# A change to a kernel

A Trainium2 kernel in raw Bass. Each change is traced through the code before it is run; then its result is given, and at the end why.

## The inputs

From the reference program:

~~~python
kernel_name = 'mk_cond_resid_d4_seqx_r8_5e7a43'
~~~

The reference program's inputs, by name, type and shape:

~~~text
x: float32 [64, 32, 512]
itok_Bx16_0_63: int32 [64, 16]
itok_B_207_1644: int32 [64]
itok_B_6_15: int32 [64]
itok_B_3_7: int32 [64]
itok_B_0_23: int32 [64]
L0_cond_Wq: float32 [4096, 512]
L0_cond_Wk: float32 [1024, 512]
L0_cond_Wv: float32 [1024, 512]
L0_cond_Wo: float32 [512, 4096]
L0_cond_q_norm_w: float32 [128]
L0_cond_k_norm_w: float32 [128]
L0_cond_k_cache: float32 [64, 32, 8, 128]
L0_cond_v_cache: float32 [64, 32, 8, 128]
L1_cond_base_weight: float32 [512, 512]
L1_cond_base_bias: float32 [512]
L1_cond_lora_A_w: float32 [32, 16, 512]
L1_cond_lora_B_w: float32 [32, 512, 16]
L2_cond_A: float32 [8, 512, 16]
L2_cond_B: float32 [8, 16, 512]
L3_cond_W: float32 [512, 512]
L3_cond_b: float32 [512]
L3_cond_lora_As: float32 [32, 512, 16]
L3_cond_lora_Bs: float32 [32, 16, 512]
~~~

## The kernel

This version passes the check below. Parts that the changes do not touch are left out, as marked.

~~~python
from contextlib import ExitStack
import numpy as np
import concourse.bass as bass
from concourse import mybir
F32 = mybir.dt.float32
F32R = mybir.dt.float32r
I32 = mybir.dt.int32
ALU = mybir.AluOpType
ACT = mybir.ActivationFunctionType
P = 128
BATCH, SEQ, HID = 64, 32, 512
D, HQ, HK = 128, 32, 8
REP = HQ // HK
PAGES, PSIZE, NPP = 64, 32, 16
CACHED = NPP * PSIZE
KEYS = CACHED + SEQ
TOKENS = BATCH * SEQ
TILES = TOKENS // P
BPT = P // SEQ
KT = HID // P
CH = 512
HPC = CH // D
V_CHUNKS = HK * D // CH
K_CHUNKS = HK * D // CH
Q_CHUNKS = HQ * D // CH
THETA, EPS = 10000.0, 1e-6
SCALE = 1.0 / float(np.sqrt(D))
MASKED = 1e30
RANK = 16
LORA_SCALE = 2.0
PI_BELOW = float(np.nextafter(np.float32(np.pi), np.float32(0)))
# ... lines 32 to 34 left out
ANGLE_STEPS = 9
TABLE_STEPS = 20
def wait(eng, sem, count):
    if isinstance(count, int) and count <= 0:
        return
    eng.wait_ge(sem, count)
def wait_all(eng, passed, *waits):
    for sem, count in waits:
        wait(eng, sem, count)
    eng.sem_inc(passed, 1)
def build_identity(eng, ident, ready):
    eng.memset(ident[:, :], 0.0).then_inc(ready, 1)
    eng.wait_ge(ready, 1)
    eng.affine_select(out=ident[:, :], in_=ident[:, :], compare_op=ALU.not_equal, fill=1.0,
                      base=0, pattern=[[-1, P]], channel_multiplier=1).then_inc(ready, 1)
def project(nc, ps, a, scratch):
    with ExitStack() as ctx:
        def sb(name, shape, dt=F32):
            return ctx.enter_context(nc.sbuf_tensor("p_" + name, shape, dt))
        def sem(name):
            return ctx.enter_context(nc.semaphore("p_" + name))
# ... lines 56 to 83 left out
        vout = sb("vout", [P, 2, CH])
        kout = sb("kout", [P, 2, BPT, HPC, SEQ])
        qout_h = sb("qout_h", [P, 2, BPT, HPC, SEQ], F32R)
        qout_l = sb("qout_l", [P, 2, BPT, HPC, SEQ], F32R)
        consts_loaded = sem("consts_loaded")
        x_loaded = sem("x_loaded")
# ... lines 90 to 114 left out
        PAIR = 2 * TILES
        V_UNITS = V_CHUNKS * TILES
        K_UNITS = K_CHUNKS * TILES
        PAIRS = (V_CHUNKS + K_CHUNKS + Q_CHUNKS) // 2
        N_ROT = (PAIRS - 1) * PAIR
        LAG = 2
        block = ctx.enter_context(nc.Block())
        def over_pairs(eng, body):
            for pair in range(3):
                body(pair, pair)
            with eng.Fori(3, PAIRS) as pair:
                body(pair, 3)
        def rot_kind(pair_kind, n):
            kind = pair_kind + (n // PAIR)
            return None if kind < 1 else "k" if kind == 1 else "q"
        @block.sync
        def _(sp):
            def load_w(chunk, par):
                wait(sp, w_lo_ready, KT * (chunk - 1))
                sp.dma_start(wraw[:, par, :, :], a["w_all"][chunk] if isinstance(chunk, int)
                             else a["w_all"][bass.ds(chunk, 1), :, :, :].rearrange("a p k n -> p (a k) n"))\
                  .then_inc(w_loaded[par], 16)
            load_w(0, 0)
            for quarter in range(4):
                wait(sp, x_lo_ready, quarter)
                sp.dma_start(xstage[:, :, :], a["xT"][:, quarter, :, :]).then_inc(x_loaded, 16)
                if quarter == 0:
                    load_w(1, 1)
            def store(pair, n, kind):
                r = PAIR * (pair - 1) + n
                par, t, c = n % 2, n % TILES, (n % PAIR) // TILES
                seqs = slice(BPT * t, BPT * t + BPT)
                if kind == "k":
                    wait(sp, k_copied, r + 1)
                    dst = scratch["k"][seqs, :, HPC * c:HPC * c + HPC, :]
                    sp.dma_start(dst.rearrange("b d h s -> d b (h s)"),
                                 kout[:, par, :, :, :].rearrange("d b h s -> d b (h s)")).then_inc(stored[par], 16)
                    return
                head = (2 * (pair - 2) + n // TILES) * HPC
                if not isinstance(head, int):
                    head = sp.snap(head)
                for name, src, done in (("qh", qout_h, q_hi_copied), ("ql", qout_l, q_lo_copied)):
                    wait(sp, done, r - K_UNITS + 1)
                    dst = scratch[name][seqs, :, bass.ds(head, HPC), :]
                    sp.dma_start(dst.rearrange("b d h s -> d b (h s)"),
                                 src[:, par, :, :, :].bitcast(F32).rearrange("d b h s -> d b (h s)"))\
                      .then_inc(stored[par], 16)
            def body(pair, kind):
                for n in range(PAIR):
                    t, c = n % TILES, n // TILES
                    if t == 0 and kind * 2 + c >= 1:
                        chunk = 2 * pair + c + 1
                        if not isinstance(pair, int):
                            chunk = sp.snap(chunk)
                        load_w(chunk, (c + 1) % 2)
                    if kind == 0:
                        wait(sp, v_copied, n + 1)
                        sp.dma_start(scratch["v"][P * t:P * t + P, CH * c:CH * c + CH], vout[:, n % 2, :])\
                          .then_inc(v_stored[n % 2], 16)
                    m = n - LAG
                    if rot_kind(kind, m):
                        store(pair, m, rot_kind(kind, m))
            over_pairs(sp, body)
            for m in range(-LAG, 0):
                store(PAIRS, m, "q")
            for par in range(2):
                sp.wait_ge(v_stored[par], 16 * V_UNITS // 2)
                sp.wait_ge(stored[par], 16 * K_UNITS // 2 + 32 * (N_ROT - K_UNITS) // 2)
            sp.wait_ge(w_loaded[0], 16 * (PAIRS + 1))
        @block.gpsimd
        def _(pool):
            pool.dma_start(pos_i[:, :], a["seqlen_by_tile"]).then_inc(consts_loaded, 16)
            pool.dma_start(row_in_seq[:, :], a["row_in_seq"]).then_inc(consts_loaded, 16)
            pool.dma_start(inv_freq[:, :], a["inv_freq"]).then_inc(consts_loaded, 16)
            pool.dma_start(norm_w[:, 0, :], a["k_norm"]).then_inc(consts_loaded, 16)
            pool.dma_start(norm_w[:, 1, :], a["q_norm"]).then_inc(consts_loaded, 16)
            build_identity(pool, ident, ident_ready)
            pool.memset(minus_half[:, :], -0.5).then_inc(pool_step, 1)
            def body(pair, kind):
                if kind == 0:
                    return
                side = 0 if kind == 1 else 1
                for n in range(PAIR):
                    r, par, t = PAIR * (pair - 1) + n, n % 2, n % TILES
                    wait(pool, proj_ready, r + 1)
                    wait(pool, rotated_ready, r - 1)
                    if kind == 1 and n == 0:
                        pool.wait_ge(table_step, TABLE_STEPS)
                    swapped = proj[:, par, :, :].rearrange("p h (a c) -> p h a c", a=2)[:, :, ::-1, :]
                    pool.tensor_tensor(by_sin[:, par, :, :].rearrange("p h (a c) -> p h a c", a=2), swapped,
                                       sin_w[:, side, t:t + 1, :].rearrange("p o (a c) -> p o a c", a=2)
                                       .to_broadcast([P, HPC, 2, D // 2]), ALU.mult).then_inc(by_sin_ready, 1)
                    pool.wait_ge(table_step, TABLE_STEPS)
                    pool.wait_ge(ss_ready, r + 1)
                    pool.tensor_scalar(mean_sq[:, par, :], ss[:, par, :], 1.0 / D, EPS, ALU.mult, ALU.add)\
                        .then_inc(pool_step, 1)
                    pool.wait_ge(pool_step, r + 2)
                    wait(pool, normed_ready, r - 1)
                    pool.tensor_tensor(rinv[:, par, :], mean_sq[:, par, :], minus_half[:, :], ALU.pow)\
                        .then_inc(rinv_ready, 1)
            over_pairs(pool, body)
        @block.scalar
        def _(act):
            def split_next(pair, n):
                t, c = n % TILES, n // TILES
                if t % 3 == 0 and 3 <= t <= 12:
                    kt, par = t // 3 - 1, (c + 1) % 2
                    act.wait_ge(w_loaded[par], 16 * (pair + 1 + c))
                    wait(act, mm_done, PAIR * pair + TILES * c)
                    act.copy(wh[:, par, kt, :], wraw[:, par, kt, :]).then_inc(w_hi_ready, 1)
            act.wait_ge(w_loaded[0], 16)
            for kt in range(KT):
                act.copy(wh[:, 0, kt, :], wraw[:, 0, kt, :]).then_inc(w_hi_ready, 1)
            for quarter in range(4):
                act.wait_ge(x_loaded, 16 * (quarter + 1))
                act.copy(xh[:, quarter, :, :], xstage[:, :, :]).then_inc(x_hi_ready, 1)
            def sines():
                act.wait_ge(table_step, ANGLE_STEPS)
                act.activation(sine[:, :, :], angle[:, :, :], ACT.Sin).then_inc(sines_ready, 1)
                act.activation(cosine, angle[:, :, :], ACT.Sin, scale=0.5).then_inc(sines_ready, 1)
            def turned_out(pair, n, kind):
                r, par = PAIR * (pair - 1) + n, n % 2
                src = ps[:, 4 + par, :].rearrange("d (h b s) -> d b h s", h=HPC, b=BPT)
                act.wait_ge(turned, r + 1)
                if kind == "k":
                    wait(act, stored[par], 16 * ((r // 2)))
                    act.copy(kout[:, par, :, :, :], src).then_inc(k_copied, 1)
                else:
                    before = 16 * (K_UNITS // 2) + 32 * (PAIR // 2) * (pair - 2) + 32 * (n // 2)
                    wait(act, stored[par], before)
                    act.copy(qout_h[:, par, :, :, :], src).then_inc(q_hi_copied, 1)
            def body(pair, kind):
                for n in range(PAIR):
                    g, par = PAIR * pair + n, n % 2
                    if kind == 0:
                        act.wait_ge(mm_done, g + 1)
                        wait(act, v_stored[par], 16 * (n // 2))
                        act.copy(vout[:, par, :], ps[:, n % 4, :]).then_inc(v_copied, 1)
                        if n == TILES - 2:
                            sines()
                    else:
                        r = PAIR * (pair - 1) + n
                        act.wait_ge(mm_done, g + 1)
                        wait(act, rotated_ready, r - 1)
                        act.copy(proj[:, par, :, :], ps[:, n % 4, :].rearrange("p (h d) -> p h d", h=HPC))\
                           .then_inc(proj_ready, 1)
                        wait(act, ss_ready, r - 1)
                        wait(act, rinv_ready, r - 1)
                        for h in range(HPC):
                            last = act.activation(square[:, par, h, :], ps[:, n % 4, D * h:D * h + D], ACT.Square,
                                                  accum_out=ss[:, par, h:h + 1])
                        last.then_inc(ss_ready, 1)
                    m = n - LAG
                    if rot_kind(kind, m):
                        turned_out(pair, m, rot_kind(kind, m))
                    split_next(pair, n)
            over_pairs(act, body)
            for m in range(-LAG, 0):
                turned_out(PAIRS, m, "q")
        @block.vector
        def _(dve):
            def split_next(pair, n):
                t, c = n % TILES, n // TILES
                if t % 3 == 0 and 3 <= t <= 12:
                    kt, par = t // 3 - 1, (c + 1) % 2
                    dve.wait_ge(w_hi_ready, KT * (2 * pair + c + 1) + kt + 1)
                    dve.tensor_tensor(wl[:, par, kt, :], wraw[:, par, kt, :], wh[:, par, kt, :].bitcast(F32),
                                      ALU.subtract).then_inc(w_lo_ready, 1)
# ... lines 283 to 291 left out
            def step(instruction):
                nonlocal done
                instruction.then_inc(table_step, 1)
                done += 1
                dve.wait_ge(table_step, done)
# ... lines 297 to 316 left out
            step(dve.tensor_scalar(norm_w[:, 1, :], norm_w[:, 1, :], -SCALE, None, ALU.mult))
            half = D // 2
            for side in range(2):
                for lo, hi in ((0, half), (half, D)):
                    w_here = norm_w[:, side, lo:hi].unsqueeze(1).to_broadcast([P, TILES, half])
                    step(dve.tensor_tensor(cos_w[:, side, :, lo:hi], cosine, w_here, ALU.mult))
                first = norm_w[:, side, 0:half].unsqueeze(1).to_broadcast([P, TILES, half])
                second = norm_w[:, side, half:D].unsqueeze(1).to_broadcast([P, TILES, half])
                step(dve.tensor_tensor(sin_w[:, side, :, half:D], sine[:, :, :], first, ALU.mult))
                step(dve.scalar_tensor_tensor(out=sin_w[:, side, :, 0:half], in0=sine[:, :, :], scalar=-1.0,
                                              in1=second, op0=ALU.mult, op1=ALU.mult))
            assert done == TABLE_STEPS, done
            def lo_out(pair, n, kind):
                if kind == "k":
                    return
                r, par = PAIR * (pair - 1) + n, n % 2
                src = ps[:, 4 + par, :].rearrange("d (h b s) -> d b h s", h=HPC, b=BPT)
                wait(dve, q_hi_copied, r - K_UNITS + 1)
                dve.tensor_tensor(qout_l[:, par, :, :, :], src, qout_h[:, par, :, :, :].bitcast(F32), ALU.subtract)\
                   .then_inc(q_lo_copied, 1)
            def body(pair, kind):
# ... lines 338 to 363 left out
        def _(pe):
            pe.wait_ge(ident_ready, 2)
            def turn(pair, n, kind):
                r, par = PAIR * (pair - 1) + n, n % 2
                pe.wait_ge(normed_ready, r + 1)
                if isinstance(r, int) and r < K_UNITS + 2:
                    wait(pe, k_copied, r - 1)
                else:
                    wait(pe, q_lo_copied, r - K_UNITS - 1)
                for h in range(HPC):
                    last = pe.transpose(ps[:, 4 + par, P * h:P * h + P], normed[:, par, h, :], ident[:, :])
                last.then_inc(turned, 1)
            def body(pair, kind):
                for n in range(PAIR):
                    g, t, c = PAIR * pair + n, n % TILES, n // TILES
                    if t == 0:
                        pe.wait_ge(w_lo_ready, KT * (2 * pair + c + 1))
                    if kind == 0 and c == 0 and t % 4 == 0:
                        pe.wait_ge(x_lo_ready, t // 4 + 1)
                    if kind == 0 or (kind == 1 and n < 4):
                        wait(pe, v_copied, g - 3)
                    else:
                        wait(pe, ss_ready, g - V_UNITS - 3)
                    cols = slice(P * (t % 4), P * (t % 4) + P)
                    for kt in range(KT):
                        for x_part, w_part in ((xh, wh), (xl, wh), (xh, wl)):
                            last = pe.matmul(ps[:, n % 4, :], x_part[:, t // 4, kt, cols], w_part[:, c, kt, :],
                                             start=(kt == 0 and x_part is xh and w_part is wh),
                                             stop=(kt == KT - 1 and w_part is wl))
                    last.then_inc(mm_done, 1)
                    m = n - LAG
                    if rot_kind(kind, m):
                        turn(pair, m, rot_kind(kind, m))
            over_pairs(pe, body)
            for m in range(-LAG, 0):
                turn(PAIRS, m, "q")
def attend(nc, ps, a, scratch):
    with ExitStack() as ctx:
        def sb(name, shape, dt=F32):
            return ctx.enter_context(nc.sbuf_tensor("a_" + name, shape, dt))
        def sem(name):
            return ctx.enter_context(nc.semaphore("a_" + name))
        RING = 4
        KEY_TILES = CACHED // P + 1
        HALF_HEADS = HK // 2
        HALF = HALF_HEADS * D
        GATHERS = KEY_TILES - 1
        V_LOADS = GATHERS + HALF_HEADS
        SLOTS = 4
        HALF_KEYS = KEYS // 2
        SETUP_STEPS = 3
        OUT_BANK = 6
        def turn_bank(n, new=False):
            return 4 + (n + n // HALF_HEADS + new) % 2
        CACHE_PARTS = 4
        kcache = sb("kcache", [P, PAGES, HK, PSIZE])
        kraw = sb("kraw", [P, 2, NPP + 1, HK, PSIZE])
        khi = sb("khi", [P, RING, KEYS], F32R)
        klo = sb("klo", [P, RING, KEYS], F32R)
        qhi = sb("qhi", [P, 2, HQ * SEQ], F32R)
        qlo = sb("qlo", [P, 2, HQ * SEQ], F32R)
        v = sb("v", [P, 2, KEY_TILES, HALF])
        key_pos = sb("key_pos", [P, KEYS])
        mask = sb("mask", [P, 2, KEYS])
        seqlen_i = sb("seqlen_i", [P, BATCH], I32)
        seqlen = sb("seqlen", [P, BATCH])
        page_of_row = sb("page_of_row", [P, BATCH * GATHERS], I32)
        half_row = sb("half_row", [P, 2])
        vrow = sb("vrow", [P, 2, BATCH * GATHERS], I32)
        vrow_now = sb("vrow_now", [P, 2, 2, GATHERS], I32)
        scores = sb("scores", [P, 2, KEYS])
        nmax = sb("nmax", [P, 2])
        probs = sb("probs", [P, SLOTS, KEYS])
        probs_new = sb("probs_new", [P, 2, HALF_HEADS, SEQ])
        sums = sb("sums", [P, 4])
        rsum = sb("rsum", [P, 4])
        probsT = sb("probsT", [P, 2, GATHERS, P])
        probsT_new = sb("probsT_new", [P, 2, P])
        oT = sb("oT", [P, 2, HK, REP * SEQ])
        ident = sb("ident", [P, P])
        consts_loaded = sem("consts_loaded")
        kcache_loaded = sem("kcache_loaded")
        kraw_loaded = [sem("kraw_loaded0"), sem("kraw_loaded1")]
        q_loaded = [sem("q_loaded0"), sem("q_loaded1")]
        v_loaded = [sem("v_loaded0"), sem("v_loaded1")]
        o_stored = [sem("o_stored0"), sem("o_stored1")]
        pool_passed = sem("pool_passed")
        dve_passed = sem("dve_passed")
        ident_ready = sem("ident_ready")
        key_pos_ready = sem("key_pos_ready")
        zeroed = sem("zeroed")
        setup_done = sem("setup_done")
        vrow_now_ready = sem("vrow_now_ready")
        mask_ready = sem("mask_ready")
        k_hi_ready = sem("k_hi_ready")
        k_lo_ready = sem("k_lo_ready")
        qk_done = sem("qk_done")
        scores_masked = sem("scores_masked")
        probs_ready = sem("probs_ready")
        probs_turned = sem("probs_turned")
        probsT_ready = sem("probsT_ready")
        new_turned = sem("new_turned")
        probsT_new_ready = sem("probsT_new_ready")
        pv_done = sem("pv_done")
        group_done = sem("group_done")
        rsum_ready = sem("rsum_ready")
        probs_scaled = sem("probs_scaled")
        new_scaled = sem("new_scaled")
        oT_ready = sem("oT_ready")
        PAIR = 2 * HK
        UNITS = BATCH * HK
        block = ctx.enter_context(nc.Block())
        def over_units(eng, step, lag):
            for n in range(PAIR):
                step(0, n)
            with eng.Fori(1, BATCH // 2) as i:
                for n in range(PAIR):
                    step(i, n)
            for n in range(lag):
                step(BATCH // 2, n)
        def there(i, n, total=UNITS):
            return not isinstance(i, int) or 0 <= PAIR * i + n < total
        @block.sync
        def _(sp):
            page = [sp.alloc_register(f"page{j}") for j in range(NPP)]
            def load_keys(b, par, source):
                sp.load(page, a["block_table"][bass.ds(b, 1), :])
                wait(sp, k_lo_ready, HK * (b - 1))
                for j in range(NPP):
                    at = sp.snap(page[j], min_val=0, max_val=PAGES - 1)
                    sp.dma_start(kraw[:, par, j, :, :], source[:, bass.ds(at, 1), :, :])\
                      .then_inc(kraw_loaded[par], 16)
                sp.dma_start(kraw[:, par, NPP, :, :], scratch["k"][bass.ds(b, 1), :, :, :]
                             .rearrange("o d h s -> d (o h) s")).then_inc(kraw_loaded[par], 16)
            def load_q(b, par):
                wait(sp, qk_done, HK * (b - 1))
                for dst, name in ((qhi, "qh"), (qlo, "ql")):
                    sp.dma_start(dst[:, par, :].bitcast(F32), scratch[name][bass.ds(b, 1), :, :, :]
                                 .rearrange("o d h s -> d (o h s)")).then_inc(q_loaded[par], 16)
            def store(b, par):
                sp.wait_ge(oT_ready, 2 * (b + 1))
                sp.dma_start(scratch["o"][bass.ds(b, 1), :, :, :].rearrange("o d h s -> d (o h s)"),
                             oT[:, par, :, :].rearrange("d h q -> d (h q)")).then_inc(o_stored[par], 16)
            def sequence(b, par):
                if not (isinstance(b, int) and b in (0, BATCH - 1)):
                    load_keys(b + 1, 1 - par, kcache)
                    load_q(b + 1, 1 - par)
                if not (isinstance(b, int) and b == 0):
                    store(b - 1, 1 - par)
            for b in range(2):
                load_keys(b, b, a["k_cacheT"])
                load_q(b, b)
            for part in range(CACHE_PARTS):
                pages = slice(PAGES // CACHE_PARTS * part, PAGES // CACHE_PARTS * (part + 1))
                sp.dma_start(kcache[:, pages, :, :], a["k_cacheT"][:, pages, :, :]).then_inc(kcache_loaded, 16)
            sp.wait_ge(kcache_loaded, 16 * CACHE_PARTS)
            sequence(0, 0)
            sequence(1, 1)
            with sp.Fori(1, BATCH // 2 - 1) as i:
                for par in range(2):
                    sequence(sp.snap(2 * i + par), par)
            sequence(BATCH - 2, 0)
            sequence(BATCH - 1, 1)
            store(BATCH - 1, 1)
            for par in range(2):
                sp.wait_ge(o_stored[par], 16 * BATCH // 2)
        @block.gpsimd
        def _(pool):
            pool.dma_start(seqlen_i[:, :], a["seqlen_all"]).then_inc(consts_loaded, 16)
            pool.dma_start(page_of_row[:, :], a["page_of_row"]).then_inc(consts_loaded, 16)
            pool.dma_start(half_row[:, :], a["half_row"]).then_inc(consts_loaded, 16)
            build_identity(pool, ident, ident_ready)
            pool.iota(key_pos[:, 0:CACHED], pattern=[[1, CACHED]], base=0, channel_multiplier=0,
                      allow_small_or_imprecise_dtypes=True).then_inc(key_pos_ready, 1)
            pool.memset(key_pos[:, CACHED:KEYS], -1.0).then_inc(key_pos_ready, 1)
            pool.wait_ge(setup_done, SETUP_STEPS)
            def gather(b, par):
                for half in range(2):
                    wait(pool, v_loaded[half], 16 * V_LOADS * (b - 1))
                pool.tensor_copy(vrow_now[:, par, :, :], vrow[:, :, bass.ds(GATHERS * b, GATHERS)])\
                    .then_inc(vrow_now_ready, 1)
                wait_all(pool, pool_passed, (vrow_now_ready, b + 1))
                for half in range(2):
                    wait_all(pool, pool_passed, (group_done, 2 * (b - 1) + half + 1))
                    for h in range(HALF_HEADS):
                        cols = slice(D * h, D * h + D)
                        pool.dma_start(v[SEQ * h:SEQ * h + SEQ, half, GATHERS, cols],
                                       scratch["v"][bass.ds(SEQ * b, SEQ), HALF * half + D * h:HALF * half + D * h + D])\
                            .then_inc(v_loaded[half], 16)
                    for j in range(GATHERS):
                        pool.indirect_dma_start(
                            v[:, half, j, :], None, a["v_rows"],
                            bass.IndirectOffsetOnAxis(ap=vrow_now[:, par, half, j:j + 1], axis=0))\
                            .then_inc(v_loaded[half], 16)
            pool.wait_ge(zeroed, 1)
            gather(0, 0)
            gather(1, 1)
            with pool.Fori(1, BATCH // 2) as i:
                for par in range(2):
                    gather(pool.snap(2 * i + par), par)
        @block.scalar
        def _(act):
            def split_high(i, n):
                u, par = PAIR * i + n, n // HK
                if n % HK == 0:
                    act.wait_ge(kraw_loaded[par], 16 * (NPP + 1) * (i + 1))
                wait(act, qk_done, u - RING + 1)
                act.copy(khi[:, n % RING, :].rearrange("d (j s) -> d j s", s=PSIZE), kraw[:, par, :, n % HK, :])\
                   .then_inc(k_hi_ready, 1)
            def exponentials(i, n):
                u, par = PAIR * i + n, n % 2
                act.wait_ge(scores_masked, u + 1)
                wait(act, probs_turned, u - SLOTS + 1)
                wait(act, new_scaled, u - SLOTS + 1)
                wait(act, rsum_ready, u - 3)
                act.activation(probs[:, n % SLOTS, :], scores[:, par, :], ACT.Exp, bias=nmax[:, par:par + 1],
                               scale=-1.0, accum_out=sums[:, n % 4:n % 4 + 1]).then_inc(probs_ready, 1)
            def turned_out(i, n):
                u, par = PAIR * i + n, n % 2
                act.wait_ge(probs_turned, u + 1)
                wait(act, pv_done, u - 1)
                act.copy(probsT[:, par, :, :].rearrange("k j q -> k (j q)"), ps[:, turn_bank(n), :])\
                   .then_inc(probsT_ready, 1)
                if n % HALF_HEADS == HALF_HEADS - 1:
                    group, g_par = (PAIR // HALF_HEADS) * i + n // HALF_HEADS, (n // HALF_HEADS) % 2
                    act.wait_ge(new_turned, group + 1)
                    wait(act, group_done, group - 1)
                    act.copy(probsT_new[:, g_par, :], ps[:, turn_bank(n, True), 0:P]).then_inc(probsT_new_ready, 1)
            def step(i, n):
                if there(i, n - 5):
                    turned_out(i, n - 5)
                if there(i, n - 3):
                    exponentials(i, n - 3)
                if there(i, n):
                    split_high(i, n)
            over_units(act, step, 5)
        @block.vector
        def _(dve):
            dve.memset(v[:, :, GATHERS, :], 0.0).then_inc(zeroed, 1)
            dve.wait_ge(consts_loaded, 48)
            dve.tensor_copy(seqlen[:, :], seqlen_i[:, :]).then_inc(setup_done, 1)
            for half in range(2):
                dve.tensor_scalar(vrow[:, half, :], page_of_row[:, :], float(2 * PSIZE), half_row[:, half:half + 1],
                                  ALU.mult, ALU.add).then_inc(setup_done, 1)
            dve.wait_ge(setup_done, SETUP_STEPS)
            dve.wait_ge(key_pos_ready, 2)
            def make_mask(i, n):
                b, par = 2 * i + n // HK, n // HK
                dve.tensor_scalar(mask[:, par, :], key_pos[:, :], seqlen[:, bass.ds(b, 1)], MASKED,
                                  ALU.is_ge, ALU.mult).then_inc(mask_ready, 1)
            def split_low(i, n):
                u, par = PAIR * i + n, (n // HK) % 2
                dve.wait_ge(k_hi_ready, u + 1)
                dve.tensor_tensor(klo[:, n % RING, :].rearrange("d (j s) -> d j s", s=PSIZE),
                                  kraw[:, par, :, n % HK, :],
                                  khi[:, n % RING, :].bitcast(F32).rearrange("d (j s) -> d j s", s=PSIZE),
                                  ALU.subtract).then_inc(k_lo_ready, 1)
            def mask_scores(i, n):
                u, par = PAIR * i + n, n % 2
                wait_all(dve, dve_passed, (qk_done, u + 1), (mask_ready, 2 * i + n // HK + 1),
                         (probs_ready, u - 1))
                dve.tensor_tensor_reduce(scores[:, par, :].rearrange("q (a k) -> q a k", a=2),
                                         ps[:, 2 * par:2 * par + 2, 0:HALF_KEYS],
                                         mask[:, (n // HK) % 2, :].rearrange("q (a k) -> q a k", a=2),
                                         1.0, 0.0 + 3e38, ALU.add, ALU.min, nmax[:, par:par + 1])\
                   .then_inc(scores_masked, 1)
            def invert_sum(i, n):
                u = PAIR * i + n
                dve.wait_ge(probs_ready, u + 1)
                dve.reciprocal(rsum[:, n % 4:n % 4 + 1], sums[:, n % 4:n % 4 + 1]).then_inc(rsum_ready, 1)
            def scale(i, n):
                u = PAIR * i + n
                dve.wait_ge(rsum_ready, u + 1)
                dve.tensor_scalar(probs[:, n % SLOTS, 0:CACHED], probs[:, n % SLOTS, 0:CACHED],
                                  rsum[:, n % 4:n % 4 + 1], None, ALU.mult).then_inc(probs_scaled, 1)
                group, place = (PAIR // HALF_HEADS) * i + n // HALF_HEADS, n % HALF_HEADS
                if place == 0:
                    wait(dve, new_turned, group - 1)
                dve.tensor_scalar(probs_new[:, (n // HALF_HEADS) % 2, place, :], probs[:, n % SLOTS, CACHED:KEYS],
                                  rsum[:, n % 4:n % 4 + 1], None, ALU.mult).then_inc(new_scaled, 1)
            def group_out(i, n):
                group, b_par = (PAIR // HALF_HEADS) * i + n // HALF_HEADS, (n // HK) % 2
                half = (n % HK) // HALF_HEADS
                if half == 0:
                    wait(dve, o_stored[b_par], 16 * (i + n // PAIR))
                dve.wait_ge(group_done, group + 1)
                dve.tensor_copy(oT[:, b_par, HALF_HEADS * half:HALF_HEADS * (half + 1), :].rearrange("d h q -> d (h q)"),
                                ps[:, OUT_BANK + half, :]).then_inc(oT_ready, 1)
            def step(i, n):
                if there(i, n) and n % HK == 0:
                    make_mask(i, n)
                if there(i, n - 4):
                    invert_sum(i, n - 4)
                if there(i, n - 3):
                    mask_scores(i, n - 3)
                if there(i, n - 4):
                    scale(i, n - 4)
                if there(i, n - 1):
                    split_low(i, n - 1)
                if there(i, n - 6) and (n - 6) % HALF_HEADS == HALF_HEADS - 1:
                    group_out(i, n - 6)
            over_units(dve, step, 6)
        @block.tensor
        def _(pe):
            pe.wait_ge(ident_ready, 2)
            def score(i, n):
                u, par, b_par, h = PAIR * i + n, n % 2, n // HK, n % HK
                if h == 0:
                    pe.wait_ge(q_loaded[b_par], 32 * (i + 1))
                pe.wait_ge(k_lo_ready, u + 1)
                wait(pe, scores_masked, u - 1)
                q_cols = slice(P * h, P * h + P)
                for part in range(2):
                    keys = slice(HALF_KEYS * part, HALF_KEYS * part + HALF_KEYS)
                    out = ps[:, 2 * par + part, 0:HALF_KEYS]
                    pe.matmul(out, qhi[:, b_par, q_cols], khi[:, n % RING, keys], start=True, stop=False)
                    pe.matmul(out, qhi[:, b_par, q_cols], klo[:, n % RING, keys], start=False, stop=False)
                    last = pe.matmul(out, qlo[:, b_par, q_cols], khi[:, n % RING, keys], start=False, stop=True)
                last.then_inc(qk_done, 1)
            def turn_probs(i, n):
                u, par = PAIR * i + n, n % 2
                pe.wait_ge(probs_scaled, u + 1)
                group, place = (PAIR // HALF_HEADS) * i + n // HALF_HEADS, n % HALF_HEADS
                if place == 1:
                    wait(pe, probsT_new_ready, group)
                else:
                    wait(pe, probsT_ready, u if place == 0 else u - 1)
                for j in range(GATHERS):
                    last = pe.transpose(ps[:, turn_bank(n), P * j:P * j + P], probs[:, n % SLOTS, P * j:P * j + P],
                                        ident[:, :])
                last.then_inc(probs_turned, 1)
                if place == HALF_HEADS - 1:
                    pe.wait_ge(new_scaled, u + 1)
                    wait(pe, probsT_ready, u)
                    pe.transpose(ps[:, turn_bank(n, True), 0:P], probs_new[:, (n // HALF_HEADS) % 2, :, :]
                                 .rearrange("q h s -> q (h s)"), ident[:, :]).then_inc(new_turned, 1)
            def weigh(i, n):
                u, par, half = PAIR * i + n, n % 2, (n % HK) // HALF_HEADS
                group, place = (PAIR // HALF_HEADS) * i + n // HALF_HEADS, n % HALF_HEADS
                if place == 0:
                    pe.wait_ge(v_loaded[half], 16 * V_LOADS * (2 * i + n // HK + 1))
                    wait(pe, oT_ready, group - 1)
                pe.wait_ge(probsT_ready, u + 1)
                for j in range(GATHERS):
                    last = pe.matmul(ps[:, OUT_BANK + half, P * place:P * place + P],
                                     v[:, half, j, D * place:D * place + D], probsT[:, par, j, :],
                                     start=(place == 0 and j == 0), stop=False)
                last.then_inc(pv_done, 1)
                if place == HALF_HEADS - 1:
                    pe.wait_ge(probsT_new_ready, group + 1)
                    for h in range(HALF_HEADS):
                        last = pe.matmul(ps[:, OUT_BANK + half, P * h:P * h + P],
                                         v[:, half, GATHERS, D * h:D * h + D], probsT_new[:, half, :],
                                         start=False, stop=(h == HALF_HEADS - 1))
                    last.then_inc(group_done, 1)
            def step(i, n):
                if there(i, n):
                    score(i, n)
                if there(i, n - 2):
                    turn_probs(i, n - 2)
                if there(i, n - 3):
                    weigh(i, n - 3)
            over_units(pe, step, 3)
def finish(nc, ps, a, scratch, out):
    with ExitStack() as ctx:
        def sb(name, shape, dt=F32):
            return ctx.enter_context(nc.sbuf_tensor("f_" + name, shape, dt))
        def sem(name):
            return ctx.enter_context(nc.semaphore("f_" + name))
        QUARTER = HQ // 8
        CHUNKS = HQ // QUARTER
        G = BPT * RANK
        STAGES = 4
        stage = sb("stage", [P, STAGES, HID])
        woh = sb("woh", [P, HQ, HID], F32R)
        wol = sb("wol", [P, HQ, HID], F32R)
        bwh = sb("bwh", [P, 2, KT, HID], F32R)
        bwl = sb("bwl", [P, 2, KT, HID], F32R)
        o_raw = sb("o_raw", [P, 2, BPT, QUARTER, SEQ])
        oh = sb("oh", [P, 2, QUARTER, P], F32R)
        ol = sb("ol", [P, 2, QUARTER, P], F32R)
        x_in = sb("x_in", [P, HID])
        x_now = sb("x_now", [P, 2, HID])
        xT = sb("xT", [P, KT, P])
        xTh = sb("xTh", [P, KT, P], F32R)
        xTl = sb("xTl", [P, KT, P], F32R)
        down = sb("down", [G, 3, HID])
        downT = sb("downT", [P, KT, G])
        up = sb("up", [P, 3, HID])
        hidden = sb("hidden", [P, P])
        own = sb("own", [G, P])
        ident = sb("ident", [P, P])
        adapter = sb("adapter", [G, 3, TILES], I32)
        rank_row = sb("rank_row", [G, 1])
        row = sb("row", [G, 3, TILES], I32)
        row_now = sb("row_now", [G, 2, 3], I32)
# ... lines 760 to 764 left out
        zeroed = sem("zeroed")
        pool_passed = sem("pool_passed")
        pe_passed = sem("pe_passed")
        ident_ready = sem("ident_ready")
# ... lines 769 to 789 left out
        PIECES = HQ + 2 * KT
        PIECES_PER_CHUNK = PIECES // CHUNKS
        def piece(p, high):
            if p < HQ:
                return (woh if high else wol)[:, p, :]
            return (bwh if high else bwl)[:, (p - HQ) // KT, p % KT, :]
        def pieces_of(t, c):
            return range(PIECES_PER_CHUNK * c, PIECES_PER_CHUNK * (c + 1)) if is_number(t, 0) else ()
        TURN_SLOT = {0: 0, 2: 1, 5: 2}
        HIDDEN_SLOT = {1: 0, 3: 1, 6: 2}
        END_SLOT = {1: 0, 4: 1, 6: 2}
        HAS_BASE = {0: 0, 2: 1}
        block = ctx.enter_context(nc.Block())
        def over_tiles(eng, tile):
            tile(0, 0)
            tile(1, 1)
            with eng.Fori(1, TILES // 2 - 1) as i:
                for par in range(2):
                    tile(eng.snap(2 * i + par), par)
            tile(TILES - 2, 0)
            tile(TILES - 1, 1)
        def is_number(t, number):
            return isinstance(t, int) and t == number
        def o_chunk(t, c):
            return scratch["o"][bass.ds(BPT * t, BPT), :, QUARTER * c:QUARTER * c + QUARTER, :]\
                .rearrange("b d h s -> d b (h s)")
        def as_loaded(buffer, par):
            return buffer[:, par, :, :, :].rearrange("d b h s -> d b (h s)")
        @block.sync
        def _(sp):
            for c in range(2):
                sp.dma_start(as_loaded(o_raw, c), o_chunk(0, c)).then_inc(o_loaded[c], 16)
            def tile(t, par):
                for c in range(CHUNKS):
                    for p in pieces_of(t, c):
                        wait(sp, w_lo_ready, p - STAGES + 1)
                        src = a["woT"][:, p, :] if p < HQ else a["baseT"][:, (p - HQ) // KT, p % KT, :]
                        sp.dma_start(stage[:, p % STAGES, :], src).then_inc(stage_loaded[p % STAGES], 16)
                    if not (is_number(t, TILES - 1) and c + 2 >= CHUNKS):
                        sp.wait_ge(o_lo_ready, CHUNKS * t + c + 1)
                        ahead = (t, c + 2) if c + 2 < CHUNKS else (t + 1, c + 2 - CHUNKS)
                        sp.dma_start(as_loaded(o_raw, c % 2), o_chunk(*ahead)).then_inc(o_loaded[c % 2], 16)
                    if c == 3:
                        wait(sp, x1_ready, t)
                        sp.dma_start(x_in[:, :], a["x"][bass.ds(P * t, P), :]).then_inc(x_loaded, 16)
                if is_number(t, 0):
                    sp.wait_ge(zeroed, 4)
                    for layer, name in ((0, "bias1"), (2, "bias3")):
                        sp.dma_start(up[G:G + 1, layer, :], a[name]).then_inc(bias_loaded, 16)
                else:
                    put(t - 1)
            def put(t):
                sp.wait_ge(x_ready, 3 * (t + 1))
                sp.dma_start(out[bass.ds(P * t, P), :], x_now[:, 1, :]).then_inc(out_stored, 16)
            over_tiles(sp, tile)
            put(TILES - 1)
            sp.wait_ge(out_stored, 16 * TILES)
        @block.gpsimd
        def _(pool):
            pool.dma_start(adapter[:, :, :], a["adapter_by_tile"]).then_inc(consts_loaded, 16)
            pool.dma_start(rank_row[:, :], a["rank_row"]).then_inc(consts_loaded, 16)
            pool.dma_start(own[:, :], a["own"]).then_inc(own_ready, 16)
            build_identity(pool, ident, ident_ready)
            pool.wait_ge(row_ready, 1)
            def gather(t, par):
                for layer in range(3):
                    wait(pool, adapters_loaded[layer], 32 * (t - 1))
                pool.tensor_copy(row_now[:, par, :], row[:, :, bass.ds(t, 1)].rearrange("g l o -> g (l o)"))\
                    .then_inc(row_now_ready, 1)
                wait_all(pool, pool_passed, (row_now_ready, t + 1))
                for layer in range(3):
                    wait_all(pool, pool_passed, (layer_done, 3 * (t - 1) + layer + 1))
                    for dst, name in ((down, "down"), (up, "up")):
                        pool.indirect_dma_start(
                            dst[0:G, layer, :], None, a[f"{name}{layer + 1}"],
                            bass.IndirectOffsetOnAxis(ap=row_now[:, par, layer:layer + 1], axis=0))\
                            .then_inc(adapters_loaded[layer], 16)
            over_tiles(pool, gather)
        @block.scalar
        def _(act):
            def split_high(t, c):
                n, par = CHUNKS * t + c, c % 2
                act.wait_ge(o_loaded[par], 16 * (CHUNKS // 2 * t + c // 2 + 1))
                wait(act, o_used, n - 1)
                act.copy(oh[:, par, :, :].rearrange("d h (b s) -> d h b s", b=BPT),
                         o_raw[:, par, :, :, :].rearrange("d b h s -> d h b s")).then_inc(o_hi_ready, 1)
            def chain(t, c):
                if c in TURN_SLOT:
                    k = 3 * t + TURN_SLOT[c]
                    turned = ps[:, 2, :].rearrange("i (k r) -> i k r", k=KT)
                    act.wait_ge(x_turned, k + 1)
                    wait(act, layer_done, k)
                    if TURN_SLOT[c] in HAS_BASE:
                        act.copy(xTh[:, :, :], turned).then_inc(xTh_ready, 1)
                    act.copy(xT[:, :, :], turned).then_inc(xT_ready, 1)
                    act.wait_ge(down_turned, k + 1)
                    act.copy(downT[:, :, :], ps[:, 3, 0:KT * G].rearrange("i (k g) -> i k g", k=KT))\
                       .then_inc(downT_ready, 1)
            def tile(t, par):
                for c in range(CHUNKS):
                    for p in pieces_of(t, c):
                        act.wait_ge(stage_loaded[p % STAGES], 16 * (p // STAGES + 1))
                        act.copy(piece(p, True), stage[:, p % STAGES, :]).then_inc(w_hi_ready, 1)
                    if c + 1 < CHUNKS:
                        split_high(t, c + 1)
                    elif not is_number(t, TILES - 1):
                        split_high(t + 1, 0)
                    if not is_number(t, 0):
                        chain(t - 1, c)
            split_high(0, 0)
            over_tiles(act, tile)
            for c in range(CHUNKS):
                chain(TILES - 1, c)
        @block.vector
        def _(dve):
# ... lines 905 to 913 left out
            def split_low(t, c):
                n, par = CHUNKS * t + c, c % 2
                dve.wait_ge(o_hi_ready, n + 1)
                dve.tensor_tensor(ol[:, par, :, :].rearrange("d h (b s) -> d h b s", b=BPT),
                                  o_raw[:, par, :, :, :].rearrange("d b h s -> d h b s"),
                                  oh[:, par, :, :].bitcast(F32).rearrange("d h (b s) -> d h b s", b=BPT),
                                  ALU.subtract).then_inc(o_lo_ready, 1)
# ... lines 921 to 946 left out
            def tile(t, par):
                for c in range(CHUNKS):
# ... lines 949 to 952 left out
                    if c + 1 < CHUNKS:
                        split_low(t, c + 1)
                    elif not is_number(t, TILES - 1):
                        split_low(t + 1, 0)
                    if not is_number(t, 0):
                        chain(t - 1, c)
                dve.wait_ge(x_loaded, 16 * (t + 1))
# ... lines 960 to 967 left out
        def _(pe):
# ... lines 969 to 982 left out
            def chain(t, c):
# ... lines 984 to 1019 left out
                if c in END_SLOT:
# ... lines 1021 to 1023 left out
                    pe.matmul(ps[:, 5 + layer, :], hidden[:, :], up[:, layer, :],
                              start=(layer not in HAS_BASE), stop=True).then_inc(layer_done, 1)
            def tile(t, par):
                for c in range(CHUNKS):
                    project_chunk(t, par, c)
                    if is_number(t, 1) and c == 0:
                        pe.wait_ge(w_lo_ready, PIECES)
                        pe.wait_ge(bias_loaded, 32)
                    if not is_number(t, 0):
                        chain(t - 1, c)
            over_tiles(pe, tile)
            for c in range(CHUNKS):
                chain(TILES - 1, c)
def build(nc, a, out):
    scratch = {
        "k": nc.dram_tensor("k_scratch", (BATCH, D, HK, SEQ), F32, kind="Internal").ap(),
        "v": nc.dram_tensor("v_scratch", (TOKENS, HK * D), F32, kind="Internal").ap(),
        "qh": nc.dram_tensor("qh_scratch", (BATCH, D, HQ, SEQ), F32, kind="Internal").ap(),
        "ql": nc.dram_tensor("ql_scratch", (BATCH, D, HQ, SEQ), F32, kind="Internal").ap(),
        "o": nc.dram_tensor("o_scratch", (BATCH, D, HQ, SEQ), F32, kind="Internal").ap(),
    }
    with nc.psum_tensor("banks", [P, 8, 512], F32) as ps:
        project(nc, ps, a, scratch)
        attend(nc, ps, a, scratch)
        finish(nc, ps, a, scratch, out)
def lay_out(x, itok_Bx16_0_63, itok_B_207_1644, itok_B_6_15, itok_B_3_7, itok_B_0_23, L0_cond_Wq, L0_cond_Wk,
            L0_cond_Wv, L0_cond_Wo, L0_cond_q_norm_w, L0_cond_k_norm_w, L0_cond_k_cache, L0_cond_v_cache,
            L1_cond_base_weight, L1_cond_base_bias, L1_cond_lora_A_w, L1_cond_lora_B_w, L2_cond_A, L2_cond_B,
            L3_cond_W, L3_cond_b, L3_cond_lora_As, L3_cond_lora_Bs):
    def by_k(w):
        return w.T.reshape(KT, P, -1).transpose(1, 0, 2)
    w_all = np.concatenate([L0_cond_Wv, L0_cond_Wk, L0_cond_Wq, L0_cond_Wv[:CH]])
    tile_of = np.arange(P) // SEQ
    flat_x = x.reshape(TOKENS, HID)
    seqlen = itok_B_207_1644
    adapters = np.stack([itok_B_6_15, itok_B_3_7, itok_B_0_23])
    return {
# ... lines 1061 to 1064 left out
        "seqlen_all": np.broadcast_to(seqlen, (P, BATCH)),
        "row_in_seq": (np.arange(P) % SEQ).astype(np.float32).reshape(P, 1),
        "inv_freq": np.broadcast_to(
            (np.float32(1) / np.float32(THETA) ** (np.arange(0, D, 2, dtype=np.float32) / np.float32(D)))
# ... lines 1069 to 1071 left out
        "k_cacheT": L0_cond_k_cache.transpose(3, 0, 2, 1),
        "v_rows": L0_cond_v_cache.reshape(PAGES * PSIZE * 2, HK * D // 2),
        "block_table": itok_Bx16_0_63,
        "page_of_row": itok_Bx16_0_63.reshape(BATCH, CACHED // P, BPT)[:, :, tile_of].transpose(2, 0, 1)
# ... lines 1076 to 1088 left out
        "rank_row": (np.arange(BPT * RANK) % RANK).astype(np.float32).reshape(-1, 1),
        "own": (np.arange(BPT * RANK)[:, None] // RANK == np.arange(P)[None, :] // SEQ).astype(np.float32),
    }
def kernel(**inputs):
# ... lines 1093 to 1096 left out
    for name, value in lay_out(**{k: np.asarray(v) for k, v in inputs.items()}).items():
        arrays[f"in_{name}"] = value = np.ascontiguousarray(value)
        aps[name] = nc.dram_tensor(f"in_{name}", value.shape, mybir.dt.from_np(value.dtype),
                                   kind="ExternalInput").ap()
    out = nc.dram_tensor("out_x", (TOKENS, HID), F32, kind="ExternalOutput").ap()
    build(nc, aps, out)
    result = run_bass_kernel_spmd(nc, [arrays], core_ids=[0])
    return result.results[0]["out_x"].reshape(BATCH, SEQ, HID)
~~~

## The check

Each version is built for the chip and then run in the instruction-level simulator with its race detector on. The run must end, and the outputs must be finite and agree with the reference within bounds. A version can fail by a data race, a semaphore race, a deadlock, NaN or inf, wrong values, a read of memory that it has not written, or a refusal by the build. The simulator fills memory that was never written with NaN and refuses most reads of bytes that still belong to an earlier tile.

## Change 1, to the kernel above

~~~diff
--- before.py
+++ after.py
@@ -408,7 +408,7 @@
         HALF_HEADS = HK // 2
         HALF = HALF_HEADS * D
         GATHERS = KEY_TILES - 1
-        V_LOADS = GATHERS + HALF_HEADS
+        HALVES = HK // HALF_HEADS
         SLOTS = 4
         HALF_KEYS = KEYS // 2
         SETUP_STEPS = 3
@@ -423,6 +423,7 @@
         qhi = sb("qhi", [P, 2, HQ * SEQ], F32R)
         qlo = sb("qlo", [P, 2, HQ * SEQ], F32R)
         v = sb("v", [P, 2, KEY_TILES, HALF])
+        v_new = sb("v_new", [P, 2, HALVES, D])
         key_pos = sb("key_pos", [P, KEYS])
         mask = sb("mask", [P, 2, KEYS])
         seqlen_i = sb("seqlen_i", [P, BATCH], I32)
@@ -446,6 +447,8 @@
         kraw_loaded = [sem("kraw_loaded0"), sem("kraw_loaded1")]
         q_loaded = [sem("q_loaded0"), sem("q_loaded1")]
         v_loaded = [sem("v_loaded0"), sem("v_loaded1")]
+        v_new_loaded = [sem("v_new_loaded0"), sem("v_new_loaded1")]
+        v_new_placed = [sem("v_new_placed0"), sem("v_new_placed1")]
         o_stored = [sem("o_stored0"), sem("o_stored1")]
         pool_passed = sem("pool_passed")
         dve_passed = sem("dve_passed")
@@ -500,6 +503,13 @@
                 for dst, name in ((qhi, "qh"), (qlo, "ql")):
                     sp.dma_start(dst[:, par, :].bitcast(F32), scratch[name][bass.ds(b, 1), :, :, :]
                                  .rearrange("o d h s -> d (o h s)")).then_inc(q_loaded[par], 16)
+            def load_new_v(b, par):
+                for half in range(HALVES):
+                    wait(sp, v_new_placed[half], HALF_HEADS * (b - 1))
+                for half in range(HALVES):
+                    src = scratch["v"][bass.ds(SEQ * b, SEQ), HALF * half:HALF * half + HALF]
+                    sp.dma_start(v_new[:, par, half, :], src.rearrange("s (h d) -> h s d", h=HALF_HEADS))\
+                      .then_inc(v_new_loaded[par], 16)
             def store(b, par):
                 sp.wait_ge(oT_ready, 2 * (b + 1))
                 sp.dma_start(scratch["o"][bass.ds(b, 1), :, :, :].rearrange("o d h s -> d (o h s)"),
@@ -508,11 +518,13 @@
                 if not (isinstance(b, int) and b in (0, BATCH - 1)):
                     load_keys(b + 1, 1 - par, kcache)
                     load_q(b + 1, 1 - par)
+                    load_new_v(b + 1, 1 - par)
                 if not (isinstance(b, int) and b == 0):
                     store(b - 1, 1 - par)
             for b in range(2):
                 load_keys(b, b, a["k_cacheT"])
                 load_q(b, b)
+                load_new_v(b, b)
             for part in range(CACHE_PARTS):
                 pages = slice(PAGES // CACHE_PARTS * part, PAGES // CACHE_PARTS * (part + 1))
                 sp.dma_start(kcache[:, pages, :, :], a["k_cacheT"][:, pages, :, :]).then_inc(kcache_loaded, 16)
@@ -537,30 +549,33 @@
                       allow_small_or_imprecise_dtypes=True).then_inc(key_pos_ready, 1)
             pool.memset(key_pos[:, CACHED:KEYS], -1.0).then_inc(key_pos_ready, 1)
             pool.wait_ge(setup_done, SETUP_STEPS)
-            def gather(b, par):
+            def gather(i, par):
+                b = 2 * i + par
+                if not isinstance(b, int):
+                    b = pool.snap(b)
                 for half in range(2):
-                    wait(pool, v_loaded[half], 16 * V_LOADS * (b - 1))
+                    wait(pool, v_loaded[half], 16 * GATHERS * (b - 1))
                 pool.tensor_copy(vrow_now[:, par, :, :], vrow[:, :, bass.ds(GATHERS * b, GATHERS)])\
                     .then_inc(vrow_now_ready, 1)
                 wait_all(pool, pool_passed, (vrow_now_ready, b + 1))
                 for half in range(2):
                     wait_all(pool, pool_passed, (group_done, 2 * (b - 1) + half + 1))
-                    for h in range(HALF_HEADS):
-                        cols = slice(D * h, D * h + D)
-                        pool.dma_start(v[SEQ * h:SEQ * h + SEQ, half, GATHERS, cols],
-                                       scratch["v"][bass.ds(SEQ * b, SEQ), HALF * half + D * h:HALF * half + D * h + D])\
-                            .then_inc(v_loaded[half], 16)
                     for j in range(GATHERS):
                         pool.indirect_dma_start(
                             v[:, half, j, :], None, a["v_rows"],
                             bass.IndirectOffsetOnAxis(ap=vrow_now[:, par, half, j:j + 1], axis=0))\
                             .then_inc(v_loaded[half], 16)
+                    wait_all(pool, pool_passed, (v_new_loaded[par], 16 * HALVES * (i + 1)))
+                    for h in range(HALF_HEADS):
+                        rows, cols = slice(SEQ * h, SEQ * h + SEQ), slice(D * h, D * h + D)
+                        pool.tensor_copy(v[rows, half, GATHERS, cols], v_new[rows, par, half, :])\
+                            .then_inc(v_new_placed[half], 1)
             pool.wait_ge(zeroed, 1)
             gather(0, 0)
-            gather(1, 1)
+            gather(0, 1)
             with pool.Fori(1, BATCH // 2) as i:
                 for par in range(2):
-                    gather(pool.snap(2 * i + par), par)
+                    gather(i, par)
         @block.scalar
         def _(act):
             def split_high(i, n):
@@ -701,7 +716,7 @@
                 u, par, half = PAIR * i + n, n % 2, (n % HK) // HALF_HEADS
                 group, place = (PAIR // HALF_HEADS) * i + n // HALF_HEADS, n % HALF_HEADS
                 if place == 0:
-                    pe.wait_ge(v_loaded[half], 16 * V_LOADS * (2 * i + n // HK + 1))
+                    pe.wait_ge(v_loaded[half], 16 * GATHERS * (2 * i + n // HK + 1))
                     wait(pe, oT_ready, group - 1)
                 pe.wait_ge(probsT_ready, u + 1)
                 for j in range(GATHERS):
@@ -710,6 +725,7 @@
                                      start=(place == 0 and j == 0), stop=False)
                 last.then_inc(pv_done, 1)
                 if place == HALF_HEADS - 1:
+                    pe.wait_ge(v_new_placed[half], HALF_HEADS * (2 * i + n // HK + 1))
                     pe.wait_ge(probsT_new_ready, group + 1)
                     for h in range(HALF_HEADS):
                         last = pe.matmul(ps[:, OUT_BANK + half, P * h:P * h + P],
~~~

### Trace

1. The hunks in order.
   - `V_LOADS` goes; `HALVES = HK // HALF_HEADS` = 2 comes.
   - New SBUF buffer `v_new` [128, 2, 2, 128] F32.
   - New semaphore pairs `v_new_loaded` (by parity) and `v_new_placed` (by half).
   - SP gets `load_new_v`: two DMAs per sequence from `scratch["v"]`.
   - `load_new_v` is called in `sequence` after `load_q`, and in the two-trip prologue.
   - `gather` takes `(i, par)`, counts `v_loaded` by `GATHERS`, drops four DMAs per half, and adds four `tensor_copy` into `v[rows, half, GATHERS, cols]`.
   - PE `weigh` uses `16 * GATHERS`, plus a wait on `v_new_placed[half]` before the new-key matmuls.

2. Constants. `HALF_HEADS` = 4, `HALF` = 512, `GATHERS` = 5 - 1 = 4. The only printed uses of `V_LOADS` were the pool wait and the PE wait, and both are replaced. Each half of a sequence now adds 4 × 16 = 64 to `v_loaded[half]`. PE waits 64 × (b + 1), with b = `2 * i + n // HK`: 64 at b = 0, 128 at b = 1, 4096 at b = 63. This matches the DMAs issued.

3. Space. `v_new` adds 2 × 2 × 128 × 4 = 2048 bytes per partition. The large attend buffers are kcache 65536, kraw 34816, khi and klo 17408, qhi and qlo 16384, and v 20480; v_new brings these to 156672. The rest (key_pos, mask, seqlen pair, page_of_row, half_row, vrow, vrow_now, scores, nmax, probs, probs_new, sums and rsum, probsT, probsT_new, oT, ident) adds 38128, giving 194800. The Trainium skill's SBUF page gives about 208 KiB usable (212992 bytes), so some 18 KB stays free.

4. Layout of the new DMA. The destination `v_new[:, par, half, :]` is [128, 128]; the source `"s (h d) -> h s d"` is [4, 32, 128]. In row order, source row 32h + s is token s, head h, and it lands on partition 32h + s. Both have 16384 elements. Does the differing dim count fail the build? Head stride 128 and token stride 1024 cannot merge, so the source has to stay three-dimensional. The page loads already pair [128, 8, 32] with [128, 1, 8, 32], but that differs only by a unit dim. The Trainium skill's DMA page chooses the engine count from the slowest dim of each side and describes transfers whose two sides' dims are split differently, so the hardware path allows it. The destination takes its partitions from dim 0 alone; the later-dim partition hazard would be on an SBUF side, and the three-dimensional side is DRAM. No printed line settles the builder's shape test, so a small risk remains.

5. The copy. `v_new[rows, par, half, :]` and `v[rows, half, GATHERS, cols]` are both [32, 128] on partitions 32h to 32h+31, in SBUF, F32, on GpSimd. Every byte read is in the DMA's 128 × 128 destination. The product uses head h of the half at columns 128h, and PE reads `v[:, half, GATHERS, D * h:D * h + D]`: the same block-diagonal placement as before. The off-diagonal blocks keep the DVE zeros, and `pool.wait_ge(zeroed, 1)` still precedes the first gather.

6. Does the pool read v_new before it is loaded? The wait is `v_new_loaded[par] >= 32 * (i + 1)`. For b = 0 (i = 0, par 0), two DMAs give 32. For b = 1 the other semaphore reaches 32. For b = 31 (i = 15, par 1) it needs 512 after 16 sequences × 32. For b = 63 it needs 1024 after 32 × 32. The full total is awaited, so a partial DMA count cannot pass, provided no later DMA of that parity adds to it; step 7 tests that.

7. SP's reuse of the slot. `load_new_v(b)` waits `v_new_placed[half] >= 4 * (b - 1)` for both halves before either DMA. For b = 2: 4, so sequence 0 is placed in both halves. For b = 3: 8, so sequence 1. For b = 63: 248, so sequences 0 to 61. The slot's prior user is b - 2, whose copies raise the semaphore on completion. The write cannot overtake a read, and the increments for b begin only after the pool has passed its waits for b - 2. That closes the premature-count question of step 6. The SP loads sequences 0 and 1 in the prologue, 2 from `sequence(1, 1)`, 3 to 62 from the loop, and 63 from `sequence(62, 0)`, always with the parity of the loaded sequence.

8. Overwriting `v`'s new-key tile. The copies for (b, half) come after `wait_all` on `group_done >= 2(b - 1) + half + 1`. That count includes the increment on the last new-key matmul of b - 1 in that half, and TensorE matmuls complete in program order. No PE read is still live.

9. PE's read. `v_new_placed[half] >= 4 * (2 * i + n // HK + 1)` at n = 3 and 7 gives 4 × (2i + 1); at 11 and 15, 4 × (2i + 2). For lagged n = -1 in a loop trip, `n // HK` = -1 gives 8i and half = 1: sequence 2i - 1, the correct one. Four completed copies per sequence satisfy it. The copies of b + 1 wait for `group_done` of b, so none can fill in for a missing one. The four earlier DMA increments moved from `v_loaded` have this wait as their replacement.

10. `v_loaded` with the smaller count. The pool waits 64 × (b - 1) before rewriting `vrow_now[par]`. Could sequence b - 1's gathers fill for b - 2's? They are issued only after `group_done` of b - 2, which PE reaches after its own full `v_loaded` wait. All of b - 2's gathers have landed by then.

11. Deadlock around the new cross-waits. SP in `sequence(b)` waits for placement of b - 1. The pool needs `group_done` for b - 2 and v_new of b - 1; the latter was issued in `sequence(b - 2)`. PE finishes `weigh` of b - 2 at a step that scores head 2 of b - 1, whose keys and queries were also issued then. ACT runs 5 units ahead and DVE 6, both within 8, so neither needs sequence b for that. `group_out` for b - 2 needs the store of b - 4, issued in `sequence(b - 3)`. At the start b = 0 and 1 skip the SP waits; at the end no load follows 63. The dependencies all point backward, with no cycle.

12. The loop index. `gather(i, par)` snaps `2 * i + par` on the pool, and uses `i + 1` directly in a wait, the form ACT uses for `kraw_loaded`. The prologue passes ints, and Fori covers 1 to 31. Four semaphores more in attend stay within the 256 on the core, of which some are reserved.

13. Weighing. The riskiest new access is SP's DMA over a v_new slot that the pool may still be copying. It is closed by `wait(sp, v_new_placed[half], HALF_HEADS * (b - 1))` for both halves ahead of both DMAs. Counts, layout and the dependency chain agree at the first, middle and last trips. The remaining doubt is the builder's handling of the two-dimensional destination against the three-dimensional source. The forecast is that the version passes.

Verdict before the run: it passes the check (chance of passing: 86 in 100).

### Result

The version failed with a data race.

~~~text
RaceCondition: Serialization hazard (Pool instruction with Q7 core 2 reading SBUF partitions 32-47 then Pool instruction with Q7 core 0 reading SBUF partitions 32-47): the earlier instruction completes at semaphore $136 >= 64 and engine Pool has only waited for $136 >= 0 when the current instruction issues; two Q7 cores both reading, or both writing, the same 16 SBUF partitions at the same time can corrupt data and hang the Pool engine (seen on trn2 hardware). Make the Pool engine wait for the earlier instruction's completion before it issues the current one.
Earlier instruction:
I-7948 :  PL DMACopy out=[dt.float32@a_v_set+1536:[[5120, 128], [1, 512]]] in=[dt.float32@in_v_rows_set:[[512, 4096], [1, 512]], dt.int32@a_vrow_now_set+3:[[16, 128], [1, 1]], R[Pool_last_index_7946]] queue=qPoolDynamic mode=Copy oob_is_err=True cce_op=AluOpType.bypass single_packet=False ant_dge_precooked=False  update:S[a_v_loaded0]+=16
Current instruction:
I-7952 :  PL TensorCopy out=[dt.float32@a_v_set+166016:[[5120, 32], [1, 128]]] in=[dt.float32@a_v_new_set+16384:[[512, 32], [1, 128]]]  update:S[a_v_new_placed0]++1
~~~

## Trying a fix

`I-7948` is the gather `j` = 3 of half 0 in sequence 0. It reads its indices from 128 partitions of `vrow_now`, so core 2 reads partitions 32-47. `I-7952` is the added `tensor_copy` for `h` = 1. Its operands start at partition 32, and the cores are counted from there, so core 0 reads the same 16 partitions. The four gathers bring `a_v_loaded0`, `$136`, to 4 × 16 = 64; before the copies the pool awaits only `v_new_loaded[par]`. The change's copies replaced DMAs and set this off. The reverse order is open too: half 1's gathers, and the next sequence's 128-partition copy into `vrow_now`, follow shifted copies unawaited. The repair tried here waits on both sides; the existing counts supply that without moving the copies.

~~~diff
--- before.py
+++ after.py
@@ -566,9 +566,11 @@
                             bass.IndirectOffsetOnAxis(ap=vrow_now[:, par, half, j:j + 1], axis=0))\
                             .then_inc(v_loaded[half], 16)
-                    wait_all(pool, pool_passed, (v_new_loaded[par], 16 * HALVES * (i + 1)))
+                    wait_all(pool, pool_passed, (v_loaded[half], 16 * GATHERS * (b + 1)),
+                             (v_new_loaded[par], 16 * HALVES * (i + 1)))
                     for h in range(HALF_HEADS):
                         rows, cols = slice(SEQ * h, SEQ * h + SEQ), slice(D * h, D * h + D)
                         pool.tensor_copy(v[rows, half, GATHERS, cols], v_new[rows, par, half, :])\
                             .then_inc(v_new_placed[half], 1)
+                    wait_all(pool, pool_passed, (v_new_placed[half], HALF_HEADS * (b + 1)))
             pool.wait_ge(zeroed, 1)
             gather(0, 0)
~~~

At b = 0 the pool awaits 64 on `v_loaded[half]` before the copies and 4 on `v_new_placed[half]` after them; at b = 63 the counts are 4096 and 256, both issued in full. The four copies touch disjoint partitions. Both new waits name increments already issued by the pool, so they add no cycle. A remaining risk is that earlier setup instructions, such as the `key_pos` memset, are also flagged, although `vrow_now_ready` follows them on each core. Chance of passing: 85 in 100.

The patched version passed the check.

The run confirms that the two waits clear the check; the patched version was not run on a chip, and neither wait was tested alone. It is a cure: the pool now awaits completion on both sides of the copies. Given up is an overlap: half 1's gathers start only once half 0's gathers have landed and its copies are done, and the next sequence's `vrow_now` copy waits for half 1's.

## Why change 1 failed

The message supplies the rule on two cores; the Trainium skill's GPSIMD page adds that consecutive Pool instructions are no barrier between cores. Before the change the block-diagonal pieces came by DMA, and the only Pool compute in `gather` was `vrow_now`'s copy, starting at partition 0, so its cores matched those of the gathers.

A chip is at risk too: the message reports corruption and hangs seen on trn2.

The trace in hindsight. Step 5 went wrong. It noted "[32, 128] on partitions 32h to 32h+31, in SBUF, F32, on GpSimd" and checked only layout, the bytes covered and the zeroing, as if a partition offset were harmless on Pool. It did not ask which Q7 cores serve a copy starting at 32, 64 or 96, or what Pool work was still in flight.

The printed code showed it: four `indirect_dma_start` over 128 rows of `vrow_now` stand just before `pool.tensor_copy(v[rows, half, GATHERS, cols], ...)`, with only the `v_new_loaded` wait between. Step 10 checked `v_loaded` only for `vrow_now` reuse, and found completion of b - 2, not of the present gathers.

No step visited the reverse neighbours, and no run reported them; the patched version orders them with its wait on `v_new_placed[half]`. Step 13 was wrong too: it called SP's slot reuse the riskiest new access and forecast a pass. The remaining doubt there, the builder's handling of the new DMA shapes, did not come about: the first run reached the race detector. The counts of steps 2, 6 and 7 hold.

To carry over. When two Pool instructions touch the same SBUF partitions, such as compute on a slice starting above 0 beside a gather or compute over all 128, map the Q7 cores of both from each operand's start partition. Where two different cores both read, or both write, the same 16 partitions, look for a Pool wait on the earlier one's completion, whichever of the two comes first.
